# Bidirectional ReLU message passing, kernel attention and gated experts on sequences

A Trainium2 kernel in raw Bass, and a series of changes to it. Each change is traced through the code, then its result is given.

The kernel runs three phases over 16 sequence pairs. Phase A takes four trips with four chains each: PE writes `bank[j]`, ACT evacuates the even chains and DVE the odd ones through eight steps, and each chain ends as a copy into `h_all`. Phases B (attention with `Exp` scores) and C (gated experts) are pipelines in which `steps` gives each engine that calls it the same sequence: an unrolled prologue, a `Fori` of two steps per trip and an unrolled tail, with slot `j` alternating by the parity of `p`. GPSIMD prepares constants and computes the normalisation scales, and SP issues the DMAs. Order between engines comes from explicit semaphores, most of whose awaited counts are written as expressions in `p`, `i` and `j`.

## The inputs

The reference program's inputs, by name, type and shape:

~~~text
x: float32 [32, 4, 250]
L0_tok_W1: float32 [64, 4]
L0_tok_b1: float32 [64]
L0_tok_W2: float32 [64, 64]
L0_tok_b2: float32 [64]
L0_tok_W3: float32 [64, 4]
L0_tok_b3: float32 [64]
L0_tok_W4: float32 [64, 64]
L0_tok_b4: float32 [64]
L0_attn_e: float32 [4, 512, 64]
L0_attn_p: float32 [512, 64]
L0_attn_ln_scale: float32 [64]
L0_attn_W_q: float32 [8, 64, 64]
L0_attn_W_k: float32 [8, 64, 64]
L0_attn_W_v: float32 [8, 64, 64]
L0_attn_W_o: float32 [64, 512]
L0_attn_gamma: float32 [1, 8, 1, 1]
L0_ffn_gate_w: float32 [64, 16]
L0_ffn_gate_b: float32 [16]
L0_ffn_w1: float32 [16, 64, 128]
L0_ffn_b1: float32 [16, 128]
L0_ffn_w2: float32 [16, 128, 64]
L0_ffn_b2: float32 [16, 64]
L0_ffn_gamma: float32 [64]
L0_ffn_beta: float32 [64]
~~~

## The kernel

This version passes the check below. Parts that the changes do not touch are left out, as marked.

~~~python
from contextlib import ExitStack
import numpy as np
import concourse.bass as bass
from concourse import mybir
ALU = mybir.AluOpType
ACT = mybir.ActivationFunctionType
AX = mybir.AxisListType
F32 = mybir.dt.float32
F32R = mybir.dt.float32r
ds = bass.ds
B, D_IN, L = 32, 4, 250
D = 64
H = 8
E = 16
F = 128
STEPS = 8
T = L // 2
PAIRS = B // 2
C = 2 * L
CH = 4
NCHUNK = PAIRS * CH
CHAINS = 4
EPS = 1e-5
BIG = 3.0e38
XROWS = 4 * D_IN
AROWS = 2 * XROWS + 2
Q_ROW, ONE_ROW, K_ROW, S_ROWS = 64, 80, 96, 112
W_ROWS = 96
C_IDENT, C_FOLD = 0, 128
C_MX, C_MW, C_MS1, C_MS2, C_MG = 192, 193, 194, 195, 196
C_IND, C_SEL = 197, 205
C_COLS = 221
# ... lines 33 to 54 left out
def build(nc, cst, xr, aw1, aw2, cw1, cw2, w2bd, w4dup, wqT, wkT, wvT, woT, wq, wk, gam, lns,
          gw, gb, w1, b1, w2, b2, fg, fb, out):
    with ExitStack() as ctx:
        def sb(name, shape, dt=F32):
            return ctx.enter_context(nc.sbuf_tensor(name, shape, dt))
        def sem(name):
            return ctx.enter_context(nc.semaphore(name))
        def f32(ap):
            return ap.bitcast(F32)
        bank = [ctx.enter_context(nc.psum_tensor(f"bank{i}", [128, 512], F32)) for i in range(8)]
# ... lines 65 to 77 left out
        awr = sb("awr", [AROWS, 2, 128], F32R)
        wqku_hi = sb("wqku_hi", [128, 3, H * D], F32R)
        wqku_lo = sb("wqku_lo", [128, 3, H * D], F32R)
        wg_hi, wg_lo = sb("wg_hi", [128, H, 2, D], F32R), sb("wg_lo", [128, H, 2, D], F32R)
        gw_hi, gw_lo = sb("gw_hi", [128, E], F32R), sb("gw_lo", [128, E], F32R)
        w1_hi, w1_lo = sb("w1_hi", [128, E, F], F32R), sb("w1_lo", [128, E, F], F32R)
        b2_hi, b2_lo = sb("b2_hi", [48, 128], F32R), sb("b2_lo", [48, 128], F32R)
        sel = sb("sel", [48, E, 128], F32R)
        g2 = sb("g2", [128, H])
        gneg = sb("gneg", [128, H])
        cap_lo, cap_hi = sb("cap_lo", [128, H]), sb("cap_hi", [128, H])
        spare = sb("spare", [T, 1])
        mhalf, eps = sb("mhalf", [T, CH]), sb("eps", [T, CH])
        h_all = sb("h_all", [T, NCHUNK, D])
        stats, aggr = sb("stats", [T, CH, 6]), sb("aggr", [T, CH, 2])
        inv = sb("inv", [T, 8, CH])
        z = sb("z", [T, CH, D])
        xn = sb("xn", [T, CH, 2, D])
        rnd1, rnd2 = sb("rnd1", [128, C], F32R), sb("rnd2", [128, C], F32R)
        s1 = [sb(f"s1_{j}", [128, C], F32R) for j in range(2)]
        s2 = [sb(f"s2_{j}", [S_ROWS, C], F32R) for j in range(2)]
        m2 = [sb(f"m2_{j}", [S_ROWS, H, C], F32R) for j in range(2)]
        qk = sb("qk", [T, CH, 2, H])
        qkw = sb("qkw", [T, CH, S_ROWS])
        lg = sb("lg", [T, 8, CH, E])
        top = sb("top", [T, 12, CH])
# ... lines 104 to 106 left out
        def phase(*tensors):
            with ExitStack() as scope:
                return [[scope.enter_context(nc.sbuf_tensor(f"{name}{j}", shape, dt)) for j in range(n)]
                        for name, n, shape, dt in tensors]
# ... lines 111 to 141 left out
        c_xt, c_rnd, c_s1, c_lg = (sem(n) for n in ("c_xt", "c_rnd", "c_s1", "c_lg"))
        c_gate, c_e, c_wtt, c_rndw, c_wt = (sem(n) for n in ("c_gate", "c_e", "c_wtt", "c_rndw", "c_wt"))
        c_up, c_wb, c_relu, c_gated, c_dn = (sem(n) for n in ("c_up", "c_wb", "c_relu", "c_gated", "c_dn"))
        c_y, c_f, c_fin, c_pinv, c_gres, c_pout, c_out = (
            sem(n) for n in ("c_y", "c_f", "c_fin", "c_pinv", "c_gres", "c_pout", "c_out"))
        def wait(eng, s, value):
            if not (isinstance(value, int) and value <= 0):
                eng.wait_ge(s, value)
        A_LOADS = [(c_sb, cst), (aw1_sb, aw1), (aw2_sb, aw2), (cw1_sb, cw1), (cw2_sb, cw2),
                   (w2bd_sb, w2bd), (w4_sb, w4dup), (gam_sb, gam), (wqT_sb, wqT), (wkT_sb, wkT),
                   (wvT_sb, wvT), (woT_sb, woT)]
        B_LOADS = [(wraw[:, 0, :], wq), (wraw[:, 1, :], wk), (lns_sb, lns), (gwraw, gw), (gb_sb, gb),
                   (w1raw, w1), (b1_sb, b1), (w2_sb, w2), (b2raw, b2), (fg_sb, fg), (fb_sb, fb)]
        BODY_B = (2, PAIRS - 2)
        BODY_C = (2, PAIRS - 2)
        def steps(eng, step, body):
            first, last = body
            for p in range(first):
                step(p, p % 2, p >= 2, p >= 1, True, True)
            with eng.Fori(0, (last - first) // 2) as i:
                for k in range(2):
                    step(i * 2 + (first + k), (first + k) % 2, True, True, True, True)
            for p in range(last, PAIRS + 2):
                step(p, p % 2, p - 2 < PAIRS, p - 1 < PAIRS, p < PAIRS, p + 1 < PAIRS)
        block = ctx.enter_context(nc.Block())
        @block.sync
        def _(sp):
            def full(t):
                return t[tuple(slice(None) for _ in t.shape)]
            for dst, src in A_LOADS:
                sp.dma_start(full(dst), full(src)).then_inc(ld_a, 16)
            for j in range(CHAINS):
                sp.dma_start(x_raw[j][:, :], xr[j, :, :]).then_inc(a_xin[j], 16)
            for dst, src in B_LOADS:
                sp.dma_start(full(dst), full(src)).then_inc(ld_b, 16)
            with sp.Fori(1, PAIRS // CHAINS) as i:
                for j in range(CHAINS):
                    sp.wait_ge(a_x, i * CHAINS - (CHAINS - 1 - j))
                    sp.dma_start(x_raw[j][:, :], xr[ds(i * CHAINS + j, 1), :, :].rearrange("a r c -> (a r) c"))\
                        .then_inc(a_xin[j], 16)
            def step_b(p, j, old2, old, new, ln):
                if new:
                    sp.wait_ge(b_s2, p + 1)
                    wait(sp, b_sc, 16 * (p - 1))
                    for k in range(2):
                        sp.dma_start(f32(m2[j][ONE_ROW + k:ONE_ROW + k + 1, :, :]),
                                     f32(s2[j][Q_ROW + k * H:Q_ROW + (k + 1) * H, :])).then_inc(b_row, 16)
            steps(sp, step_b, BODY_B)
            with sp.Fori(0, PAIRS) as i:
                sp.wait_ge(c_pout, i + 1)
                sp.dma_start(out[ds(i * 2, 2), :, :].rearrange("b (k t) d -> t (b k) d", k=2), res[:, :, :])\
                    .then_inc(c_out, 16)
            sp.wait_ge(c_out, 16 * PAIRS)
        @block.gpsimd
        def _(gp):
            count = [0]
            def done(ins):
                count[0] += 1
                ins.then_inc(s_prepg, 1)
                gp.wait_ge(s_prepg, count[0])
            for j in range(CHAINS):
                done(gp.memset(state[j][:, :, :], 0.0))
                done(gp.memset(shifted[j][:, :, :], 0.0))
                done(gp.memset(f32(x_st[j][32:34, :]), 1.0))
            for j in range(2):
                done(gp.memset(f32(m2[j][64:96, :, :]), 0.0))
            done(gp.memset(qkw[:, :, :], 0.0))
            done(gp.memset(wtok[:, :, :], 0.0))
            done(gp.memset(eps[:, :], EPS))
            done(gp.memset(mhalf[:, :], -0.5))
            done(gp.memset(qkw[:, :, ONE_ROW:ONE_ROW + 2], 1.0))
            done(gp.iota(lg[:, 7, 0, :].bitcast(mybir.dt.int32), [[-1, E]], base=E, channel_multiplier=0))
            done(gp.tensor_copy(desc[:, :], lg[:, 7, 0, :].bitcast(mybir.dt.int32)))
            gp.wait_ge(ld_a, 16 * len(A_LOADS))
            gp.wait_ge(ld_b, 16 * len(B_LOADS))
            for j in range(2):
                done(gp.tensor_copy(m2[j][K_ROW:S_ROWS, :, :],
                                    c_sb[K_ROW:S_ROWS, C_IND:C_IND + H].unsqueeze(2).to_broadcast([2 * H, H, C])))
            for rows in (slice(0, 32), slice(32, 48)):
                n = rows.stop - rows.start
                done(gp.tensor_copy(sel[rows, :, :], c_sb[rows, C_SEL:C_SEL + E].unsqueeze(2).to_broadcast([n, E, 128])))
            gp.wait_ge(s_prep, PREP_W)
            for q, src in ((0, 0), (1, 1), (2, 3)):
                done(gp.tensor_copy(wqku_hi[:, q, :], wraw[:, src, :]))
            graw = wraw[:, 2, :].rearrange("p (h d) -> p h d", h=H)
            for k in range(2):
                done(gp.tensor_copy(wg_hi[:, :, k, :], graw))
            done(gp.tensor_copy(gw_hi[:, :], gwraw[:, :]))
            done(gp.tensor_copy(b2_hi[:, :], b2raw[:, :]))
            done(gp.tensor_copy(w1_hi[:, :, :], w1raw[:, :, :]))
            for q, src in ((0, 0), (1, 1), (2, 3)):
                done(gp.tensor_tensor(wqku_lo[:, q, :], wraw[:, src, :], f32(wqku_hi[:, q, :]), ALU.subtract))
            for k in range(2):
                done(gp.tensor_tensor(wg_lo[:, :, k, :], graw, f32(wg_hi[:, :, k, :]), ALU.subtract))
            done(gp.tensor_tensor(gw_lo[:, :], gwraw[:, :], f32(gw_hi[:, :]), ALU.subtract))
            done(gp.tensor_tensor(b2_lo[:, :], b2raw[:, :], f32(b2_hi[:, :]), ALU.subtract))
            done(gp.tensor_tensor(w1_lo[:, :, :], w1raw[:, :, :], f32(w1_hi[:, :, :]), ALU.subtract))
            assert count[0] == PREP_G
            lns4 = lns_sb[:, :].unsqueeze(1).unsqueeze(1).to_broadcast([T, CH, 2, D])
            gneg4 = gneg[0:T, :].unsqueeze(1).unsqueeze(1).to_broadcast([T, CH, 2, H])
            def b_scales(p):
                n = 7 * p
                gp.wait_ge(b_ln, 2 * p + 2)
                wait(gp, b_z, p)
                var = aggr[:, :, 1]
                gp.tensor_tensor(inv[:, 0, :], var, eps[:, :], ALU.add).then_inc(b_inv, 1)
                gp.wait_ge(b_inv, n + 1)
                gp.tensor_tensor(inv[:, 1, :], inv[:, 0, :], mhalf[:, :], ALU.pow).then_inc(b_inv, 1)
# ... lines 250 to 253 left out
                gp.wait_ge(b_inv, n + 4)
                gp.tensor_tensor(inv[:, 4, :], inv[:, 3, :], eps[:, :], ALU.add).then_inc(b_inv, 1)
                gp.wait_ge(b_inv, n + 5)
                gp.tensor_tensor(inv[:, 5, :], inv[:, 4, :], mhalf[:, :], ALU.pow).then_inc(b_inv, 1)
# ... lines 258 to 261 left out
                gp.tensor_tensor(xn[:, :, :, :], z[:, :, :].unsqueeze(2).to_broadcast([T, CH, 2, D]),
                                 lns4, ALU.mult).then_inc(b_xn, 1)
            def step_b(p, j, old2, old, new, ln):
                if isinstance(p, int) and p == 0:
                    b_scales(0)
                if new:
                    gp.wait_ge(b_red, 8 * p + 8)
                    wait(gp, b_qt, p)
                    gp.tensor_tensor(
                        qkw[:, :, Q_ROW:Q_ROW + 2 * H].rearrange("p c (a h) -> p c a h", a=2),
                        qk[:, :, 0, :].unsqueeze(2).to_broadcast([T, CH, 2, H]), gneg4, ALU.mult).then_inc(b_qkw, 1)
                    gp.tensor_tensor(
                        qkw[:, :, K_ROW:K_ROW + 2 * H].rearrange("p c (a h) -> p c a h", a=2),
                        qk[:, :, 1, :].unsqueeze(2).to_broadcast([T, CH, 2, H]), gneg4, ALU.mult).then_inc(b_qkw, 1)
                if ln:
                    b_scales(p + 1)
            steps(gp, step_b, BODY_B)
            def c_scales(p):
                gp.wait_ge(c_ln, 2 * p + 2)
                wait(gp, c_hn, p)
                gp.tensor_tensor(inv[:, 0, :], aggr[:, :, 1], eps[:, :], ALU.add).then_inc(c_inv, 1)
                gp.wait_ge(c_inv, 2 * p + 1)
                gp.tensor_tensor(inv[:, 1, :], inv[:, 0, :], mhalf[:, :], ALU.pow).then_inc(c_inv, 1)
                gp.wait_ge(c_hn, p + 1)
                wait(gp, c_xt, p)
                gp.tensor_copy(xn[:, :, :, :], hn_all[:, ds(p * CH, CH), :].unsqueeze(2).to_broadcast([T, CH, 2, D]))\
                    .then_inc(c_xn, 1)
            def c_result(p):
                gp.wait_ge(c_fin, 4 * p + 3)
                gp.tensor_tensor(inv2[:, 0, :], aggr2[:, :, 1], eps[:, :], ALU.add).then_inc(c_pinv, 1)
                gp.wait_ge(c_pinv, 2 * p + 1)
                gp.tensor_tensor(inv2[:, 1, :], inv2[:, 0, :], mhalf[:, :], ALU.pow).then_inc(c_pinv, 1)
# ... lines 294 to 301 left out
                gp.tensor_tensor(res[:, :, :], yz[:, 2, :, :], h_all[:, ds(p * CH, CH), :], ALU.add).then_inc(c_pout, 1)
            def step_c(p, j, old2, old, new, ln):
                if isinstance(p, int) and p == 0:
                    c_scales(0)
                if old2:
                    c_result(p - 2)
                if ln:
                    c_scales(p + 1)
            steps(gp, step_c, BODY_C)
        @block.scalar
        def _(act):
            def evac(j, k, i):
                act.wait_ge(a_mm[j], i * STEPS + k + 1)
                ps = bank[j][:, 0:C].rearrange("p (b l) -> p b l", b=2)
                if k < STEPS - 1:
                    act.activation(state[j][:, :, 1:L + 1], ps, ACT.Relu).then_inc(a_st[j], 2)
                else:
                    wait(act, a_c, i * CHAINS)
                    act.activation(shifted[j][0:64, :, 1:L], ps[0:64, :, 0:L - 1], ACT.Relu).then_inc(a_st[j], 1)
                    act.activation(shifted[j][64:128, :, 0:L - 1], ps[64:128, :, L - 2::-1], ACT.Relu)\
                        .then_inc(a_st[j], 1)
            with act.Fori(0, PAIRS // CHAINS) as i:
                for j in range(CHAINS):
                    act.wait_ge(a_xin[j], i * 16 + 16)
                    act.activation(x_rnd[j][:, :], x_raw[j][:, :], ACT.Copy).then_inc(a_rnd, 1)
                for k in range(STEPS):
                    for j in range(0, CHAINS, 2):
                        evac(j, k, i)
                for j in range(0, CHAINS, 2):
                    act.wait_ge(a_c, i * CHAINS + j + 1)
                    act.activation(miu[j][:, :], bank[4 + j][:, 0:C], ACT.Relu).then_inc(a_miu0, 1)
                for j in range(0, CHAINS, 2):
                    act.wait_ge(a_t, i * CHAINS + j + 1)
                    act.activation(h_all[:, ds(i * CHAINS * CH + j * CH, CH), :],
                                   bank[j][0:T, :].rearrange("p (c d) -> p c d", c=CH)[:, :, 0:D], ACT.Copy)\
                        .then_inc(a_h, 1)
            def evac_y(p, b):
                act.wait_ge(b_pv, 8 * p + 4 * b + 4)
                wait(act, b_f, 2 * p + b)
                act.activation(y_att[:, :], bank[1][:, 0:L], ACT.Copy).then_inc(b_y, 1)
            def step_b(p, j, old2, old, new, ln):
                for v in range(8):
                    if old:
                        for c in range(2):
                            n = 2 * v + c
                            act.wait_ge(b_sc, 16 * (p - 1) + n + 1)
                            wait(act, b_pv, 8 * (p - 1) + v - 1)
                            act.activation(prob[n % 4][:, :, :],
                                           bank[4 + n % 4][0:T, 0:C].rearrange("p (h l) -> p h l", h=2),
                                           ACT.Exp).then_inc(b_exp, 1)
                    if v == 0 and old2:
                        evac_y(p - 2, 1)
                    if v == 4 and old:
                        evac_y(p - 1, 0)
                    if new and v == 0:
                        act.wait_ge(b_xt, p + 1)
                        wait(act, b_s1, p)
                        act.activation(rnd1[:, :], bank[0][:, 0:C], ACT.Copy).then_inc(b_rnd, 1)
                        wait(act, b_sc, 16 * (p - 1))
                        act.activation(s2[j][0:64, :], bank[0][0:64, 0:C], ACT.Copy).then_inc(b_rnd, 1)
                    if new and 1 <= v <= 4:
                        c = v - 1
                        for q in range(2):
                            act.wait_ge(b_pj, 20 * p + 3 * c + q + 1)
                            wait(act, b_red, 8 * p + 2 * c + q - 1)
                            act.activation(sq[q][:, :], bank[2 + (3 * c + q) % 2][0:T, :], ACT.Square)\
                                .then_inc(b_ev, 1)
                        act.wait_ge(b_pj, 20 * p + 3 * c + 3)
                        wait(act, b_pv, 8 * (p - 1))
                        act.activation(u_sb[j][:, c, :], bank[2 + (3 * c + 2) % 2][0:T, :], ACT.Copy)\
                            .then_inc(b_ev, 1)
                    if new and v >= 5:
                        for h in range(3 * (v - 5), min(3 * (v - 5) + 3, H)):
                            act.wait_ge(b_pj, 20 * p + 12 + h + 1)
                            wait(act, b_sc, 16 * (p - 1))
                            act.activation(m1[j][:, h, :], bank[2 + h % 2][:, 0:C], ACT.Copy).then_inc(b_ev, 1)
                    if new and v == 6:
                        act.wait_ge(b_qt, p + 1)
                        wait(act, b_s2, p)
                        act.activation(rnd2[64:S_ROWS, :], bank[0][64:S_ROWS, 0:C], ACT.Copy).then_inc(b_rnd2, 1)
            def step_b_tail(p, j, old2, old, new, ln):
                if isinstance(p, int) and p == PAIRS + 1:
                    evac_y(p - 2, 1)
                else:
                    step_b(p, j, old2, old, new, ln)
            steps(act, step_b_tail, BODY_B)
            def step_c(p, j, old2, old, new, ln):
                for v in range(8):
                    if old:
# ... lines 391 to 403 left out
                    if new and v == 3:
                        act.wait_ge(c_gate, GATE * p + GATE_D)
                        act.activation(top[:, 7, :], top[:, 6, :], ACT.Exp).then_inc(c_e, 1)
                    if new and v == 5:
# ... lines 408 to 412 left out
        def _(dve):
            count = [0]
            def done(ins):
                count[0] += 1
                ins.then_inc(s_prep, 1)
                dve.wait_ge(s_prep, count[0])
# ... lines 419 to 430 left out
            dve.wait_ge(s_wprod, 1)
            dve.tensor_tensor(wraw[:, 2, :].rearrange("p (h d) -> p h d", h=H),
                              bank[6][:, :].rearrange("p (h d) -> p h d", h=H),
                              g2[:, :].unsqueeze(2).to_broadcast([128, H, D]), ALU.mult)
            done(dve.tensor_copy(wraw[:, 3, :], bank[7][:, :]))
            assert count[0] == PREP_W
            def evac(j, k, i):
                dve.wait_ge(a_mm[j], i * STEPS + k + 1)
                ps = bank[j][:, 0:C].rearrange("p (b l) -> p b l", b=2)
                if k < STEPS - 1:
                    dve.tensor_scalar(state[j][:, :, 1:L + 1], ps, 0.0, None, ALU.max).then_inc(a_st[j], 2)
                else:
                    wait(dve, a_c, i * CHAINS)
                    dve.tensor_scalar(shifted[j][0:64, :, 1:L], ps[0:64, :, 0:L - 1], 0.0, None, ALU.max)\
                        .then_inc(a_st[j], 1)
                    dve.tensor_scalar(shifted[j][64:128, :, 0:L - 1], ps[64:128, :, L - 2::-1], 0.0, None, ALU.max)\
                        .then_inc(a_st[j], 1)
            dve.wait_ge(s_prepg, PREP_GA)
            with dve.Fori(0, PAIRS // CHAINS) as i:
                for j in range(CHAINS):
                    dve.wait_ge(a_rnd, i * CHAINS + j + 1)
                    if j == 0:
                        dve.wait_ge(a_c, i * CHAINS)
                    dve.scalar_tensor_tensor(x_st[j][0:2 * XROWS, :], f32(x_rnd[j][:, :]),
                                             c_sb[0:2 * XROWS, C_MX:C_MX + 1], x_raw[j][:, :],
                                             ALU.mult, ALU.add).then_inc(a_x, 1)
                for k in range(STEPS):
                    for j in range(1, CHAINS, 2):
                        evac(j, k, i)
                for j in range(1, CHAINS, 2):
                    dve.wait_ge(a_c, i * CHAINS + j + 1)
                    dve.tensor_scalar(miu[j][:, :], bank[4 + j][:, 0:C], 0.0, None, ALU.max).then_inc(a_miu1, 1)
                for j in range(1, CHAINS, 2):
                    dve.wait_ge(a_t, i * CHAINS + j + 1)
                    dve.tensor_copy(h_all[:, ds(i * CHAINS * CH + j * CH, CH), :],
                                    bank[j][0:T, :].rearrange("p (c d) -> p c d", c=CH)[:, :, 0:D]).then_inc(a_h, 1)
            def norm(p, s_ln, s_inv, invs, row, s_out, dst, at):
                for c in range(CH):
                    last = dve.bn_stats(stats[:, c, :], h_all[:, ds(p * CH + c, 1), :])
                last.then_inc(s_ln, 1)
                dve.wait_ge(s_ln, 2 * p + 1)
                dve.memset(spare[:, :], 0.0)
                for c in range(CH):
                    last = dve.bn_aggr(aggr[:, c, :], stats[:, c, :])
# ... lines 475 to 477 left out
                for c in range(CH):
                    last = dve.tensor_scalar(dst[:, at(c), :], h_all[:, ds(p * CH + c, 1), :],
                                             aggr[:, c, 0:1], inv[:, row, c:c + 1], ALU.subtract, ALU.mult)
                last.then_inc(s_out, 1)
            def norm_b(p):
                wait(dve, b_xn, p)
                norm(p, b_ln, b_inv, 7, 6, b_z, z, lambda c: slice(c, c + 1))
            def residual(p, b):
                dve.wait_ge(b_f, 2 * p + b + 1)
                rows = h_all[:, ds(p * CH + 2 * b, 2), :]
                dve.tensor_tensor(rows, bank[0][0:T, 0:2 * D].rearrange("p (c d) -> p c d", c=2), rows, ALU.add)\
                    .then_inc(b_res, 1)
            def step_b(p, j, old2, old, new, ln):
                if isinstance(p, int) and p == 0:
                    dve.wait_ge(a_h, PAIRS)
                    norm_b(0)
                for v in range(8):
                    if old:
                        for c in range(2):
                            n = 2 * v + c
                            dve.wait_ge(b_exp, 16 * (p - 1) + n + 1)
                            for hh in range(2):
                                h = (2 * v + hh) % H
                                part = prob[n % 4][:, hh, :]
                                last = dve.tensor_scalar(part, part, cap_hi[0:T, h:h + 1], cap_lo[0:T, h:h + 1],
                                                         ALU.min, ALU.max)
                            last.then_inc(b_cap, 1)
                    if v == 1 and old2:
                        residual(p - 2, 1)
                    if v == 6 and old:
                        residual(p - 1, 0)
                    if new and v == 0:
                        dve.wait_ge(b_rnd, 2 * p + 2)
                        wait(dve, b_sc, 16 * (p - 1))
                        dve.scalar_tensor_tensor(s1[j][:, :], f32(rnd1[:, :]), c_sb[:, C_MS1:C_MS1 + 1],
                                                 bank[0][:, 0:C], ALU.mult, ALU.add).then_inc(b_s1, 1)
                    if new and 1 <= v <= 4:
                        c = v - 1
                        if c == 0:
                            wait(dve, b_qkw, 2 * p)
                        for q in range(2):
                            dve.wait_ge(b_ev, 20 * p + 3 * c + q + 1)
                            dve.tensor_reduce(qk[:, c, q, :], sq[q][:, :].rearrange("p (h d) -> p h d", h=H),
                                              AX.X, ALU.add).then_inc(b_red, 1)
                    if new and v >= 5:
                        for h in range(3 * (v - 5), min(3 * (v - 5) + 3, H)):
                            dve.wait_ge(b_ev, 20 * p + 12 + h + 1)
                            dve.tensor_tensor(m2[j][0:64, h, :], bank[2 + h % 2][0:64, 0:C], f32(m1[j][0:64, h, :]),
                                              ALU.subtract).then_inc(b_gl, 1)
                    if new and v == 6:
                        dve.wait_ge(b_rnd2, p + 1)
                        dve.scalar_tensor_tensor(s2[j][64:S_ROWS, :], f32(rnd2[64:S_ROWS, :]),
                                                 c_sb[64:S_ROWS, C_MS2:C_MS2 + 1], bank[0][64:S_ROWS, 0:C],
                                                 ALU.mult, ALU.add).then_inc(b_s2, 1)
                    if ln and v == 7:
                        norm_b(p + 1)
            def step_b_tail(p, j, old2, old, new, ln):
                if isinstance(p, int) and p == PAIRS + 1:
                    residual(p - 2, 1)
                else:
                    step_b(p, j, old2, old, new, ln)
            steps(dve, step_b_tail, BODY_B)
            def norm_c(p):
                norm(p, c_ln, c_inv, 2, 1, c_hn, hn_all, lambda c: ds(p * CH + c, 1))
            def gates(p, part):
                n = [GATE * p + (0 if part == 0 else GATE_D)]
                def done(ins):
                    n[0] = n[0] + 1
                    ins.then_inc(c_gate, 1)
                    dve.wait_ge(c_gate, n[0])
                def wide(t):
                    return t.unsqueeze(2).to_broadcast([T, CH, E])
# ... lines 550 to 589 left out
            def result2(p):
                dve.wait_ge(c_pinv, 2 * p + 2)
                wait(dve, c_gres, 2 * p)
                for c in range(CH):
                    last = dve.tensor_scalar(yz[:, 0, c, :], yt[:, c, :], aggr2[:, c, 0:1], inv2[:, 1, c:c + 1],
                                             ALU.subtract, ALU.mult)
                last.then_inc(c_fin, 1)
            def step_c(p, j, old2, old, new, ln):
                if isinstance(p, int) and p == 0:
                    dve.wait_ge(b_res, 2 * PAIRS)
                    norm_c(0)
                for v in range(8):
# ... lines 602 to 627 left out
                    if ln and v == 6:
                        norm_c(p + 1)
            steps(dve, step_c, BODY_C)
        @block.tensor
        def _(pe):
            pe.wait_ge(ld_a, 16 * len(A_LOADS))
            for h in range(H):
                pe.matmul(bank[6][:, h * D:(h + 1) * D], wqT_sb[:, h, :], wkT_sb[:, h, :], start=True, stop=True)
                last = pe.matmul(bank[7][:, h * D:(h + 1) * D], wvT_sb[:, h, :], woT_sb[:, h, :],
                                 start=True, stop=True)
            last.then_inc(s_wprod, 1)
            pe.wait_ge(s_prep, PREP_W)
            pe.wait_ge(s_prepg, PREP_GA)
            with pe.Fori(0, PAIRS // CHAINS) as i:
                for k in range(STEPS):
                    for j in range(CHAINS):
                        if k == 0:
                            pe.wait_ge(a_x, i * CHAINS + j + 1)
                            pe.wait_ge(a_h, i * CHAINS)
                        else:
                            pe.wait_ge(a_st[j], (i * STEPS + k) * 2)
                        last = pe.matmul(bank[j][:, 0:C], aw[:, :], x_st[j][:, :], start=True, stop=k == 0)
                        if k:
                            last = pe.matmul(bank[j][:, 0:C].rearrange("p (b l) -> p b l", b=2), w2bd_sb[:, :],
                                             state[j][:, :, 0:L], start=False, stop=True)
                        last.then_inc(a_mm[j], 1)
                for j in range(CHAINS):
                    pe.wait_ge(a_st[j], (i * STEPS + STEPS) * 2)
                    pe.matmul(bank[4 + j][:, 0:C], cw[:, :], x_st[j][:, :], start=True, stop=False)
                    pe.matmul(bank[4 + j][:, 0:C].rearrange("p (b l) -> p b l", b=2), w4_sb[:, :],
                              shifted[j][:, :, :], start=False, stop=True).then_inc(a_c, 1)
                for j in range(CHAINS):
                    pe.wait_ge((a_miu0, a_miu1)[j % 2], i * 2 + j // 2 + 1)
# ... lines 661 to 663 left out
            def products(p, v, jj):
                b = v // 4
                pe.wait_ge(b_cap, 16 * p + 2 * v + 2)
                if v % 4 == 0:
                    wait(pe, b_y, 2 * p + b)
                for hh in range(2):
                    h = (2 * v + hh) % H
                    for c in range(2):
                        last = pe.matmul(bank[1][64 * c:64 * c + 64, 0:L], u_sb[jj][:, 2 * b + c, h * D:(h + 1) * D],
                                         prob[(2 * v + c) % 4][:, hh, :], start=h == 0, stop=h == H - 1)
                last.then_inc(b_pv, 1)
            def fold_b(p, b):
                pe.wait_ge(b_y, 2 * p + b + 1)
                for c in range(2):
                    last = pe.matmul(bank[0][0:T, c * D:(c + 1) * D], y_att[:, c * T:(c + 1) * T], fold,
                                     start=True, stop=True)
                last.then_inc(b_f, 1)
            def step_b(p, j, old2, old, new, ln):
                o = 1 - j
                for v in range(8):
# ... lines 684 to 709 left out
                    if old2 and v == 1:
                        if new:
                            pe.wait_ge(b_s1, p + 1)
                            pe.wait_ge(b_rnd, 2 * p + 2)
                        fold_b(p - 2, 1)
                    if new and 1 <= v <= 4:
                        c = v - 1
                        if c == 0:
                            pe.wait_ge(b_s1, p + 1)
                            pe.wait_ge(b_rnd, 2 * p + 2)
                        for q in range(3):
                            n = 3 * c + q
# ... lines 722 to 742 left out
                    if new and v == 6:
                        pe.wait_ge(b_qkw, 2 * p + 2)
                        wait(pe, b_res, 2 * (p - 1) + 1)
                        for c in range(CH):
                            last = pe.transpose(bank[0][0:S_ROWS, c * T:(c + 1) * T], qkw[:, c, :], ident[0:T, 0:T])
                        last.then_inc(b_qt, 1)
            def step_b_tail(p, j, old2, old, new, ln):
                if isinstance(p, int) and p == PAIRS + 1:
                    products(p - 2, 7, j)
                    wait(pe, b_res, 2 * (p - 1) - 1)
                    fold_b(p - 2, 1)
                else:
                    step_b(p, j, old2, old, new, ln)
            pe.wait_ge(s_prepg, PREP_G)
            pe.wait_ge(a_h, PAIRS)
            steps(pe, step_b_tail, BODY_B)
            def down(p, v, jj):
                y = bank[6 + jj]
                if v == 0:
                    wait(pe, c_y, p - 1)
                    pe.matmul(y[:, 0:C], b2_hi[:, :], wt[jj][:, :], start=True, stop=False, skip_group_check=True)
                    pe.matmul(y[:, 0:C], b2_lo[:, :], wt[jj][:, :], start=False, stop=False, skip_group_check=True)
                pe.wait_ge(c_gated, 16 * p + 2 * v + 2)
                for k in range(2):
                    e = 2 * v + k
                    last = pe.matmul(y[64 * k:64 * k + 64, 0:C], w2_sb[:, e, :], gated[e % 4][:, :],
                                     start=False, stop=v == 7, skip_group_check=True)
                last.then_inc(c_dn, 1)
            def step_c(p, j, old2, old, new, ln):
                o = 1 - j
                for v in range(8):
# ... lines 774 to 785 left out
                    if v == 0 and old2:
                        down(p - 2, 7, j)
                    if v > 0 and old:
                        down(p - 1, v - 1, o)
                    if new and v == 0:
                        pe.wait_ge(c_xn, p + 1)
                        wait(pe, c_wt, p)
                        for c in range(CH):
                            last = pe.transpose(bank[0][:, c * T:(c + 1) * T],
                                                xn[:, c, :, :].rearrange("p a d -> p (a d)"), ident[0:T, 0:T])
                        last.then_inc(c_xt, 1)
                    if old2 and v == 1:
                        pe.wait_ge(c_y, p - 1)
                        wait(pe, c_gate, GATE * (p if new else PAIRS))
                        for c in range(CH):
                            last = pe.matmul(bank[1][0:T, c * D:(c + 1) * D], y_moe[:, c * T:(c + 1) * T], fold,
                                             start=True, stop=True)
                        last.then_inc(c_f, 1)
                    if new and v == 2:
                        pe.wait_ge(c_s1, p + 1)
                        wait(pe, c_fin, 4 * (p - 2) + 1)
                        for c in range(CH):
                            for w, first in ((gw_hi, True), (gw_lo, False)):
                                last = pe.matmul(bank[1][0:T, c * E:(c + 1) * E], s1[j][:, c * T:(c + 1) * T], w[:, :],
                                                 start=first, stop=not first)
                        last.then_inc(c_lg, 1)
                    if new and v == 5:
                        pe.wait_ge(c_gate, GATE * (p + 1))
                        for c in range(CH):
                            last = pe.transpose(bank[0][0:W_ROWS, c * T:(c + 1) * T], wtok[:, c, :], ident[0:T, 0:T])
                        last.then_inc(c_wtt, 1)
            pe.wait_ge(b_res, 2 * PAIRS)
            steps(pe, step_c, BODY_C)
PREP_A = 4
PREP_W = 7
PREP_GA = 3 * CHAINS
PREP_G = PREP_GA + 29
GATE_D = 13
GATE = GATE_D + 5
def kernel(**inputs):
    import concourse.bacc as bacc
    from concourse.bass_utils import run_bass_kernel_spmd
    def a(name):
        return np.asarray(inputs[name])
    def rows(x, n):
        return np.broadcast_to(x[None], (n,) + x.shape)
    def stacked(w, rev_left, rev_right, fwd_left, fwd_right, bias):
# ... lines 833 to 844 left out
    def bias_rows(b):
        o = np.zeros((AROWS, 128), np.float32)
        o[AROWS - 2:, :] = np.concatenate([b, b])
        return o
    x = a("x").reshape(PAIRS, 2, D_IN, L).transpose(0, 2, 1, 3)
    xr = np.concatenate([np.tile(x, (1, 4, 1, 1)), np.tile(x[..., ::-1], (1, 4, 1, 1))], axis=1)
# ... lines 851 to 859 left out
    arrays = {
# ... lines 861 to 867 left out
        "w4dup": np.tile(W4T, (2, 2)),
# ... lines 869 to 872 left out
        "wq": np.tile(w_q.transpose(1, 0, 2).reshape(D, H * D), (2, 1)),
        "wk": np.tile(w_k.transpose(1, 0, 2).reshape(D, H * D), (2, 1)),
        "gam": rows(a("L0_attn_gamma").reshape(H), 128),
        "lns": rows(a("L0_attn_ln_scale"), T),
        "gw": np.tile(a("L0_ffn_gate_w"), (2, 1)),
        "gb": rows(a("L0_ffn_gate_b"), T),
        "w1": np.tile(a("L0_ffn_w1").transpose(1, 0, 2), (2, 1, 1)),
# ... lines 880 to 887 left out
    for name, v in arrays.items():
        v = np.ascontiguousarray(v)
        ins[f"in_{name}"] = v
        args[name] = nc.dram_tensor(f"in_{name}", v.shape, mybir.dt.from_np(v.dtype), kind="ExternalInput").ap()
    out = nc.dram_tensor("out", (B, L, D), F32, kind="ExternalOutput").ap()
# ... lines 893 to 896 left out
~~~

## The check

Each version is built for the chip and then run in the instruction-level simulator with its race detector on. The run must end, and the outputs must be finite and agree with the reference within bounds. A version can fail by a data race (a PSUM bank conflict among them), a semaphore race, a deadlock, NaN or inf, wrong values, a read of memory that it has not written, or a refusal by the build. The simulator fills memory that was never written with NaN and refuses most reads of bytes that still belong to an earlier tile.

## Change 1, to the kernel above

~~~diff
--- before.py
+++ after.py
@@ -86,7 +86,7 @@
         g2 = sb("g2", [128, H])
         gneg = sb("gneg", [128, H])
         cap_lo, cap_hi = sb("cap_lo", [128, H]), sb("cap_hi", [128, H])
-        spare = sb("spare", [T, 1])
+        spare, spare2 = sb("spare", [T, 1]), sb("spare2", [T, 1])
         mhalf, eps = sb("mhalf", [T, CH]), sb("eps", [T, CH])
         h_all = sb("h_all", [T, NCHUNK, D])
         stats, aggr = sb("stats", [T, CH, 6]), sb("aggr", [T, CH, 2])
@@ -152,8 +152,8 @@
                    (wvT_sb, wvT), (woT_sb, woT)]
         B_LOADS = [(wraw[:, 0, :], wq), (wraw[:, 1, :], wk), (lns_sb, lns), (gwraw, gw), (gb_sb, gb),
                    (w1raw, w1), (b1_sb, b1), (w2_sb, w2), (b2raw, b2), (fg_sb, fg), (fb_sb, fb)]
-        BODY_B = (2, PAIRS - 2)
-        BODY_C = (2, PAIRS - 2)
+        BODY_B = (3, PAIRS - 1)
+        BODY_C = (3, PAIRS - 1)
         def steps(eng, step, body):
             first, last = body
             for p in range(first):
@@ -207,6 +207,9 @@
                 done(gp.memset(f32(m2[j][64:96, :, :]), 0.0))
             done(gp.memset(qkw[:, :, :], 0.0))
             done(gp.memset(wtok[:, :, :], 0.0))
+            for counter in (a_c, a_h):
+                gp.memset(spare2[:, :], 0.0).then_inc(counter, 1)
+                gp.wait_ge(counter, 1)
             done(gp.memset(eps[:, :], EPS))
             done(gp.memset(mhalf[:, :], -0.5))
             done(gp.memset(qkw[:, :, ONE_ROW:ONE_ROW + 2], 1.0))
@@ -316,7 +319,7 @@
                 if k < STEPS - 1:
                     act.activation(state[j][:, :, 1:L + 1], ps, ACT.Relu).then_inc(a_st[j], 2)
                 else:
-                    wait(act, a_c, i * CHAINS)
+                    act.wait_ge(a_c, i * CHAINS + 1)
                     act.activation(shifted[j][0:64, :, 1:L], ps[0:64, :, 0:L - 1], ACT.Relu).then_inc(a_st[j], 1)
                     act.activation(shifted[j][64:128, :, 0:L - 1], ps[64:128, :, L - 2::-1], ACT.Relu)\
                         .then_inc(a_st[j], 1)
@@ -328,7 +331,7 @@
                     for j in range(0, CHAINS, 2):
                         evac(j, k, i)
                 for j in range(0, CHAINS, 2):
-                    act.wait_ge(a_c, i * CHAINS + j + 1)
+                    act.wait_ge(a_c, i * CHAINS + j + 2)
                     act.activation(miu[j][:, :], bank[4 + j][:, 0:C], ACT.Relu).then_inc(a_miu0, 1)
                 for j in range(0, CHAINS, 2):
                     act.wait_ge(a_t, i * CHAINS + j + 1)
@@ -440,7 +443,7 @@
                 if k < STEPS - 1:
                     dve.tensor_scalar(state[j][:, :, 1:L + 1], ps, 0.0, None, ALU.max).then_inc(a_st[j], 2)
                 else:
-                    wait(dve, a_c, i * CHAINS)
+                    dve.wait_ge(a_c, i * CHAINS + 1)
                     dve.tensor_scalar(shifted[j][0:64, :, 1:L], ps[0:64, :, 0:L - 1], 0.0, None, ALU.max)\
                         .then_inc(a_st[j], 1)
                     dve.tensor_scalar(shifted[j][64:128, :, 0:L - 1], ps[64:128, :, L - 2::-1], 0.0, None, ALU.max)\
@@ -450,7 +453,7 @@
                 for j in range(CHAINS):
                     dve.wait_ge(a_rnd, i * CHAINS + j + 1)
                     if j == 0:
-                        dve.wait_ge(a_c, i * CHAINS)
+                        dve.wait_ge(a_c, i * CHAINS + 1)
                     dve.scalar_tensor_tensor(x_st[j][0:2 * XROWS, :], f32(x_rnd[j][:, :]),
                                              c_sb[0:2 * XROWS, C_MX:C_MX + 1], x_raw[j][:, :],
                                              ALU.mult, ALU.add).then_inc(a_x, 1)
@@ -458,7 +461,7 @@
                     for j in range(1, CHAINS, 2):
                         evac(j, k, i)
                 for j in range(1, CHAINS, 2):
-                    dve.wait_ge(a_c, i * CHAINS + j + 1)
+                    dve.wait_ge(a_c, i * CHAINS + j + 2)
                     dve.tensor_scalar(miu[j][:, :], bank[4 + j][:, 0:C], 0.0, None, ALU.max).then_inc(a_miu1, 1)
                 for j in range(1, CHAINS, 2):
                     dve.wait_ge(a_t, i * CHAINS + j + 1)
@@ -489,7 +492,7 @@
                     .then_inc(b_res, 1)
             def step_b(p, j, old2, old, new, ln):
                 if isinstance(p, int) and p == 0:
-                    dve.wait_ge(a_h, PAIRS)
+                    dve.wait_ge(a_h, PAIRS + 1)
                     norm_b(0)
                 for v in range(8):
                     if old:
~~~

The change has `gp` raise `a_c` and `a_h` once each after a memset of `spare2`, adds one to the `a_c` waits and to DVE's `a_h` wait, and sets `BODY_B` and `BODY_C` to `(3, PAIRS - 1)`. Two things are to be checked: whether PE's `a_h` waits still order its writes after every read of `bank[j]`, and whether `steps` keeps slots and flags right for every `p`.

`a_h` now has three writers: `gp` adds 1, and ACT and DVE each add 1 per `h_all` copy, 16 copies in all. PE still waits with `pe.wait_ge(a_h, i * CHAINS)`: 0 in the first trip, then 4, 8 and 12. Taken alone, the 4 could be met by `gp` and three copies, but PE's `a_x` wait in front of it already follows all four copies, so the fourth read of `bank[j]` stays covered.

The 0 breaks sooner. Before its loop PE waits for `s_prepg` at `PREP_GA` = 12, all counted ahead of both `spare2` memsets. DVE's `a_c` wait of 1 needs only the first memset. PE's whole first trip, and ACT's first copy out of `bank[0]`, can therefore run with the `a_h` memset outstanding, and ACT's increment can satisfy `gp.wait_ge(a_h, 1)` in its place.

`steps` unrolls 0 to 2, loops six trips over 3 to 14 with `j` 1 then 0, and ends with 15 to 17. `ln` is true at 14 (15 < 16) and false at 15. Slots and flags hold; the semaphore race on `a_h` stays.

Verdict: it fails with a semaphore race.

Result: the version failed with a semaphore race.

~~~text
SemaphoreRace: Activation (I-758) increments semaphore 124:a_h from 1 to 2 and is not ordered after Pool (I-223)'s wait for it >= 1, which can be met by Pool (I-221) (incremented it to 1) and also by this update: on hardware the wait may pass after either.
~~~

## Change 2, to the kernel above

~~~diff
--- before.py
+++ after.py
@@ -86,7 +86,7 @@
         g2 = sb("g2", [128, H])
         gneg = sb("gneg", [128, H])
         cap_lo, cap_hi = sb("cap_lo", [128, H]), sb("cap_hi", [128, H])
-        spare = sb("spare", [T, 1])
+        spare, spare2 = sb("spare", [T, 1]), sb("spare2", [T, 1])
         mhalf, eps = sb("mhalf", [T, CH]), sb("eps", [T, CH])
         h_all = sb("h_all", [T, NCHUNK, D])
         stats, aggr = sb("stats", [T, CH, 6]), sb("aggr", [T, CH, 2])
@@ -152,8 +152,8 @@
                    (wvT_sb, wvT), (woT_sb, woT)]
         B_LOADS = [(wraw[:, 0, :], wq), (wraw[:, 1, :], wk), (lns_sb, lns), (gwraw, gw), (gb_sb, gb),
                    (w1raw, w1), (b1_sb, b1), (w2_sb, w2), (b2raw, b2), (fg_sb, fg), (fb_sb, fb)]
-        BODY_B = (2, PAIRS - 2)
-        BODY_C = (2, PAIRS - 2)
+        BODY_B = (3, PAIRS - 1)
+        BODY_C = (3, PAIRS - 1)
         def steps(eng, step, body):
             first, last = body
             for p in range(first):
@@ -207,6 +207,9 @@
                 done(gp.memset(f32(m2[j][64:96, :, :]), 0.0))
             done(gp.memset(qkw[:, :, :], 0.0))
             done(gp.memset(wtok[:, :, :], 0.0))
+            for counter in (a_c, a_h):
+                gp.memset(spare2[:, :], 0.0).then_inc(counter, 1)
+                gp.wait_ge(counter, 1)
             done(gp.memset(eps[:, :], EPS))
             done(gp.memset(mhalf[:, :], -0.5))
             done(gp.memset(qkw[:, :, ONE_ROW:ONE_ROW + 2], 1.0))
@@ -316,7 +319,7 @@
                 if k < STEPS - 1:
                     act.activation(state[j][:, :, 1:L + 1], ps, ACT.Relu).then_inc(a_st[j], 2)
                 else:
-                    wait(act, a_c, i * CHAINS)
+                    act.wait_ge(a_c, i * CHAINS + 1)
                     act.activation(shifted[j][0:64, :, 1:L], ps[0:64, :, 0:L - 1], ACT.Relu).then_inc(a_st[j], 1)
                     act.activation(shifted[j][64:128, :, 0:L - 1], ps[64:128, :, L - 2::-1], ACT.Relu)\
                         .then_inc(a_st[j], 1)
@@ -328,7 +331,7 @@
                     for j in range(0, CHAINS, 2):
                         evac(j, k, i)
                 for j in range(0, CHAINS, 2):
-                    act.wait_ge(a_c, i * CHAINS + j + 1)
+                    act.wait_ge(a_c, i * CHAINS + j + 2)
                     act.activation(miu[j][:, :], bank[4 + j][:, 0:C], ACT.Relu).then_inc(a_miu0, 1)
                 for j in range(0, CHAINS, 2):
                     act.wait_ge(a_t, i * CHAINS + j + 1)
@@ -440,7 +443,7 @@
                 if k < STEPS - 1:
                     dve.tensor_scalar(state[j][:, :, 1:L + 1], ps, 0.0, None, ALU.max).then_inc(a_st[j], 2)
                 else:
-                    wait(dve, a_c, i * CHAINS)
+                    dve.wait_ge(a_c, i * CHAINS + 1)
                     dve.tensor_scalar(shifted[j][0:64, :, 1:L], ps[0:64, :, 0:L - 1], 0.0, None, ALU.max)\
                         .then_inc(a_st[j], 1)
                     dve.tensor_scalar(shifted[j][64:128, :, 0:L - 1], ps[64:128, :, L - 2::-1], 0.0, None, ALU.max)\
@@ -450,7 +453,7 @@
                 for j in range(CHAINS):
                     dve.wait_ge(a_rnd, i * CHAINS + j + 1)
                     if j == 0:
-                        dve.wait_ge(a_c, i * CHAINS)
+                        dve.wait_ge(a_c, i * CHAINS + 1)
                     dve.scalar_tensor_tensor(x_st[j][0:2 * XROWS, :], f32(x_rnd[j][:, :]),
                                              c_sb[0:2 * XROWS, C_MX:C_MX + 1], x_raw[j][:, :],
                                              ALU.mult, ALU.add).then_inc(a_x, 1)
@@ -458,7 +461,7 @@
                     for j in range(1, CHAINS, 2):
                         evac(j, k, i)
                 for j in range(1, CHAINS, 2):
-                    dve.wait_ge(a_c, i * CHAINS + j + 1)
+                    dve.wait_ge(a_c, i * CHAINS + j + 2)
                     dve.tensor_scalar(miu[j][:, :], bank[4 + j][:, 0:C], 0.0, None, ALU.max).then_inc(a_miu1, 1)
                 for j in range(1, CHAINS, 2):
                     dve.wait_ge(a_t, i * CHAINS + j + 1)
@@ -643,7 +646,7 @@
                     for j in range(CHAINS):
                         if k == 0:
                             pe.wait_ge(a_x, i * CHAINS + j + 1)
-                            pe.wait_ge(a_h, i * CHAINS)
+                            pe.wait_ge(a_h, i * CHAINS + 1)
                         else:
                             pe.wait_ge(a_st[j], (i * STEPS + k) * 2)
                         last = pe.matmul(bank[j][:, 0:C], aw[:, :], x_st[j][:, :], start=True, stop=k == 0)
@@ -754,7 +757,7 @@
                 else:
                     step_b(p, j, old2, old, new, ln)
             pe.wait_ge(s_prepg, PREP_G)
-            pe.wait_ge(a_h, PAIRS)
+            pe.wait_ge(a_h, PAIRS + 1)
             steps(pe, step_b_tail, BODY_B)
             def down(p, v, jj):
                 y = bank[6 + jj]
~~~

The change has `gp` raise `a_c` and `a_h` once each after a memset of `spare2`, adds one to the `a_c` waits and to PE's `a_h` waits, and sets both loop bodies to `(3, PAIRS - 1)`. Two things are to be checked: whether `steps` gives every `p` its right slot and flags, and whether DVE's `a_h` wait of `PAIRS` orders each `h_all` read after its write.

With (3, 15), `steps` unrolls `p` = 0, 1, 2, loops `(15 - 3) // 2` = 6 trips over 3 to 14, and ends with 15, 16, 17. `(first + k) % 2` gives 1 then 0, the parity of `p`. The loop's `ln` needs `p + 1 < PAIRS`, at most 15 < 16. In the tail `ln` drops at 15, `new` at 16 and `old` at 17. This place holds.

`a_h` gets 17 increments: one from `gp`, placed first by PE's wait of 1, and four per trip. After three trips it is 13. The last trip adds ACT's copies for `j` 0 and 2 and DVE's for 1 and 3. DVE then waits for `PAIRS` = 16, three of those four: ACT's `j` = 2 copy or DVE's own `j` = 3 copy can supply the third. The count does not tell which is outstanding, a semaphore race.

A chip would read right data: `norm_b(0)` reads chunks 0 to 3, covered by PE's second-trip wait of 5, and `norm_b(1)` follows DVE's `b_rnd2` wait, hence PE's `PAIRS + 1`.

Verdict: it fails with a semaphore race.

Result: the version failed with a semaphore race.

~~~text
SemaphoreRace: DVE (I-2293) waits for semaphore $124 a_h >= 16, which can be met by Activation (I-758) (incremented it to 14), DVE (I-2269) (incremented it to 15), Activation (I-770) (incremented it to 16) and also by Activation (I-758) (incremented it to 14), DVE (I-2269) (incremented it to 15), DVE (I-2281) (incremented it to 17): on hardware the wait may pass after either.
~~~

## Change 3, to the kernel above

~~~diff
--- before.py
+++ after.py
@@ -328,7 +328,7 @@
                     for j in range(0, CHAINS, 2):
                         evac(j, k, i)
                 for j in range(0, CHAINS, 2):
-                    act.wait_ge(a_c, i * CHAINS + j + 1)
+                    act.wait_ge(a_c, i * CHAINS + j + 2)
                     act.activation(miu[j][:, :], bank[4 + j][:, 0:C], ACT.Relu).then_inc(a_miu0, 1)
                 for j in range(0, CHAINS, 2):
                     act.wait_ge(a_t, i * CHAINS + j + 1)
@@ -440,7 +440,7 @@
                 if k < STEPS - 1:
                     dve.tensor_scalar(state[j][:, :, 1:L + 1], ps, 0.0, None, ALU.max).then_inc(a_st[j], 2)
                 else:
-                    wait(dve, a_c, i * CHAINS)
+                    dve.wait_ge(a_c, i * CHAINS + 1)
                     dve.tensor_scalar(shifted[j][0:64, :, 1:L], ps[0:64, :, 0:L - 1], 0.0, None, ALU.max)\
                         .then_inc(a_st[j], 1)
                     dve.tensor_scalar(shifted[j][64:128, :, 0:L - 1], ps[64:128, :, L - 2::-1], 0.0, None, ALU.max)\
~~~

The change raises by one the `a_c` count that ACT awaits before writing `miu[j]`, and the one that DVE awaits before writing `shifted[j]` in the last step. Two things are to be checked: whether PE can raise `a_c` to `i * CHAINS + 1` before DVE writes `shifted[1]`, and whether PE can reach `i * CHAINS + j + 2` before ACT writes `miu[j]`.

`a_c` is raised by PE alone, once per chain and trip. For `j` = 0 PE waits for `a_st[0]` at `(i * STEPS + STEPS) * 2`: seven increments of 2 and two of 1, all from ACT, whose own wait is still `i * CHAINS`. Before that PE issues its `k` = 7 matmuls for every chain; those for chains 1 and 3 need DVE's `k` = 6 evacuations, which precede the new wait in DVE's order. So `i * CHAINS + 1` arrives without that trip's DVE writes to `shifted[1]`, and it includes the old count that guards the previous trip's reads.

`miu[0]` awaits `i * CHAINS + 2`, PE's `j` = 1 result, which needs `a_st[1]` from DVE, released above. `miu[2]` awaits `i * CHAINS + 4`: that needs `a_st[2]`, from an ACT evacuation issued before `miu[0]`, and `a_st[3]` from DVE. PE waits for `a_miu0` only after its fourth `a_c`. The Trainium skill's page "TensorE: Matmul & The Clock Gate" says matmuls complete in program order, so each higher count includes `bank[4 + j]`. The largest wait is 16, the total of `a_c`.

Verdict: it passes the check.

Result: the version passed the check.
